# A change to a kernel

A Trainium2 kernel in raw Bass. Each change is traced through the code before it is run; then its result is given, and at the end why.

## The inputs

From the reference program:

~~~python
kernel_name = 'mk_gnn_ffn_d1_gnn_r8_7a94a8'
_drawn_inputs = setup_inputs
def setup_inputs(seed: int=0):
    np.random.seed(seed)
    _w = jnp.asarray
    def _rec_inputs():
        import jax
        import jax.numpy as jnp
        _gk = jax.random.key(seed)
        x = -0.0003713 + 1 * jax.random.normal(jax.random.fold_in(_gk, 1), (6250, 256), jnp.float32)
        src = jax.random.randint(jax.random.fold_in(_gk, 2), (100000,), 0, 6250, jnp.int32)
        dst = jnp.minimum((6250 * jax.random.uniform(jax.random.fold_in(_gk, 3), (100000,)) ** 2.0).astype(jnp.int32), 49999)
        _o = jnp.argsort(dst, stable=True)
        src = src[_o]
        dst = dst[_o]
        return (x, src, dst)
    x, src, dst = _rec_inputs()
    def _L0_gnn_setup():
        import jax, jax.numpy as jnp
        import numpy as np
        N, E, D_IN, D_OUT = (6250, 200000, 256, 256)
        key = jax.random.key(seed)
        k1, k2, k3, k4, k5, k6 = jax.random.split(key, 6)
        x = jax.random.normal(k1, (N, D_IN), dtype=jnp.float32)
        edge_index = jax.random.randint(k2, (2, E), 0, N, dtype=jnp.int64)
        s = 1.0 / np.sqrt(D_IN)
        W1 = jax.random.uniform(k3, (D_OUT, D_IN), minval=-s, maxval=s, dtype=jnp.float32)
        b1 = jax.random.uniform(k4, (D_OUT,), minval=-s, maxval=s, dtype=jnp.float32)
        W2 = jax.random.uniform(k5, (D_OUT, D_IN), minval=-s, maxval=s, dtype=jnp.float32)
        b2 = jax.random.uniform(k6, (D_OUT,), minval=-s, maxval=s, dtype=jnp.float32)
        return {'x': x, 'W1': W1, 'b1': b1, 'W2': W2, 'b2': b2, 'edge_index': edge_index}
    _L0_gnn_all = _L0_gnn_setup()
    _L0_gnn_in = {k: v for k, v in _L0_gnn_all.items() if k in ('W1', 'b1', 'W2', 'b2')}
    del _L0_gnn_all
    def _L0_ffn_setup():
        import jax, jax.numpy as jnp
        import numpy as np
        B, S, D, H, E, K = (8, 1024, 256, 1024, 8, 2)
        key = jax.random.key(seed)
        ks = jax.random.split(key, 7)
        s_in = 1.0 / np.sqrt(D)
        s_hid = 1.0 / np.sqrt(H)
        return {'x': jax.random.normal(ks[0], (B, S, D), dtype=jnp.float32), 'Wg': jax.random.uniform(ks[1], (E, D), jnp.float32, -s_in, s_in), 'bg': jax.random.uniform(ks[2], (E,), jnp.float32, -s_in, s_in), 'W1': jax.random.uniform(ks[3], (E, H, D), jnp.float32, -s_in, s_in), 'b1': jax.random.uniform(ks[4], (E, H), jnp.float32, -s_in, s_in), 'W2': jax.random.uniform(ks[5], (E, D, H), jnp.float32, -s_hid, s_hid), 'b2': jax.random.uniform(ks[6], (E, D), jnp.float32, -s_hid, s_hid)}
    _L0_ffn_all = _L0_ffn_setup()
    _L0_ffn_in = {k: v for k, v in _L0_ffn_all.items() if k in ('Wg', 'bg', 'W1', 'b1', 'W2', 'b2')}
    del _L0_ffn_all
    return {'x': x, 'src': src, 'dst': dst, 'L0_gnn_W1': _L0_gnn_in['W1'], 'L0_gnn_b1': _L0_gnn_in['b1'], 'L0_gnn_W2': _L0_gnn_in['W2'], 'L0_gnn_b2': _L0_gnn_in['b2'], 'L0_ffn_Wg': _L0_ffn_in['Wg'], 'L0_ffn_bg': _L0_ffn_in['bg'], 'L0_ffn_W1': _L0_ffn_in['W1'], 'L0_ffn_b1': _L0_ffn_in['b1'], 'L0_ffn_W2': _L0_ffn_in['W2'], 'L0_ffn_b2': _L0_ffn_in['b2']}
def setup_inputs(seed=0):
    import zlib
    import numpy as np
    out = dict(_drawn_inputs(seed))
    spreads = {}
    factors = {'L0_ffn_b1': 6.405, 'L0_ffn_b2': 5.036}
    for name, (base, spread) in spreads.items():
        noise = np.random.default_rng([zlib.crc32(name.encode()), seed]).standard_normal(out[name].shape)
        drawn = base * np.exp(spread * noise) if base else spread * noise
        out[name] = jnp.asarray(drawn.astype(out[name].dtype))
    for name, factor in factors.items():
        out[name] = (out[name] * factor).astype(out[name].dtype)
    return out
~~~

## The kernel

This version passes the check below. Parts that the changes do not touch are left out, as marked.

~~~python
from contextlib import ExitStack
import concourse.bass as bass
from concourse import mybir
ALU = mybir.AluOpType
ACT = mybir.ActivationFunctionType
AX = mybir.AxisListType
F32 = mybir.dt.float32
F16 = mybir.dt.float16
I32 = mybir.dt.int32
ENG = mybir.EngineType
P = 128
N = 6250
D = 256
DK = D // P
H = 1024
HB = H // P
E = 8
K = 2
EDGES = 100000
NT = -(-N // P)
TAIL = N - (NT - 1) * P
U = 7
NB = NT // U
NP = NT * P
W = D + 1
EPS = 1e-5
EP = 125
EC = EDGES // EP
COLS = [128, 176, 240, 256]
NG = len(COLS)
COL0 = [sum(COLS[:g]) for g in range(NG + 1)]
HALVES = 2
UNIT = HALVES * P
UNITS = [-(-EP * c // UNIT) for c in COLS]
UNIT0 = [sum(UNITS[:g]) for g in range(NG + 1)]
CH = [HALVES * u for u in UNITS]
SEGS = [-(-(u + NT - 1) // 8) * 8 for u in UNITS]
SEG0 = [sum(SEGS[:g]) for g in range(NG + 1)]
RUN = SEGS[0:NG - 1] + [UNITS[NG - 1] + NT - 1]
ALL = SEG0[NG - 1] + RUN[NG - 1]
# ... lines 41 to 48 stand in the diff
RT = [c // WIDE for c in COLS]
RT0 = [sum(RT[:g]) for g in range(NG + 1)]
OH0 = [2 * a for a in RT0]
PC = 8
BY_ACT = 4
FIRST_PLACED = (33, 50)
PT = [c // PC for c in COLS]
PT0 = [sum(PT[:g]) for g in range(NG + 1)]
OHB = 3
QUAD = 4
NPS = 4
YB = 12
AHEAD = 10
LAG = 2
def parts_of(span):
    a, b = 8 * span // 100, 42 * span // 100
    return (0, a), a + LAG + 1, (a + LAG + 2, b), b + LAG + 1, (b + LAG + 2, span)
COUNT, START, RANK, WHERE, PLACE = zip(*(parts_of(n - 16) for n in SEGS[0:NG - 1]))
TABLE = [(r[0] + 6, r[0] + 10, r[0] + 14, n - 15, n - 11, n - 7) for r, n in zip(RANK, SEGS)]
SELF = (4, 116)
FIRST = UNITS[NG - 1] - 3
DRAIN = FIRST + NT + 18
TINY = 1e-30
assert SELF[1] + 6 <= FIRST
UE = U * E
CHUNK = [0, 14, 35, 42, 49]
NCH = len(CHUNK) - 1
LATE = 35
TC = 7
RX = 3
NA = 10
RING3 = SEG0[NG - 1] + FIRST
RANKED = 32
LATE_BESIDE = {0: range(35, 37), 1: range(37, 42), 2: range(42, 47), 3: range(47, 49)}
TAKEN = (3, 8)
def bank_of(n):
    return n % NPS if n < RING3 else (n - RING3) % 3
def free_after(n):
    return n - NPS + 1 if n < RING3 else max(RING3, n - 3 + 1)
NOWHERE = 1 << 20
T = 128
TT = T // P
def most_blocks(n, buckets, size):
    return (n + buckets * (size - 1)) // size
TILES = most_blocks(K * N, E, T)
TILES += TILES % 2
SLOTS = TILES * T
SC = SLOTS // P
COLS_E = K * NT
TX = -(-COLS_E // TC)
FB = CHUNK[1]
COLS_A = K * FB
TA = COLS_A // TC
SB = SC - NA
assert NA * T + E * (T - 1) <= COLS_A * P and COLS_A % TC == 0 and NA % 2 == 0 and TT == 1
def scaled_before(g, c):
    return PT0[g] * PC + c - (PC - BY_ACT) * PT[0] if g else c // PC * BY_ACT + c % PC
class Count:
    def __init__(self):
        self.k = 0
    def value(self):
        return self.k
    def up(self):
        self.k += 1
        return self.k
def share(window, total, k):
    a, b = window
    if not a <= k < b:
        return range(0)
    return range(total * (k - a) // (b - a), total * (k - a + 1) // (b - a))
def gnn_moe(nc, x, src, dst, gw1t, gw2t, gb1, gb2, wgt, bg, w1, b1, w2, b2, out):
    ytab = nc.dram_tensor("ytab", [NP, D], F32, kind="Internal").ap()
    xtab = nc.dram_tensor("xtab", [NP + 1, D], F32, kind="Internal").ap()
    ptab = nc.dram_tensor("ptab", [K * NP, 1], F32, kind="Internal").ap()
    xtab_a = nc.dram_tensor("xtab_a", [FB * P + 1, D], F32, kind="Internal").ap()
    ptab_a = nc.dram_tensor("ptab_a", [COLS_A * P, 1], F32, kind="Internal").ap()
    with ExitStack() as ctx:
        def sb(name, shape, dt=F32):
            return ctx.enter_context(nc.sbuf_tensor(name, shape, dt))
        def sem(name):
            return ctx.enter_context(nc.semaphore(name))
        bank = [ctx.enter_context(nc.psum_tensor(f"bank{i}", [P, 512], F32)) for i in range(8)]
        rank_a, rank_b, placed, misc = bank[4:8]
        ident = sb("ident", [P, P])
        ones = sb("ones", [P, P])
        before = sb("before", [P, P])
        iota = sb("iota", [P, P + 1])
        iota_c = sb("iota_c", [P, 512], F16)
        zeros = sb("zeros", [P, P], F16)
        ones16 = sb("ones16", [P, P], F16)
        tri16 = sb("tri16", [P, P], F16)
        rem16 = sb("rem16", [P, P], F16)
        lanes16 = sb("lanes16", [P, P], F16)
        down = sb("down", [P, E])
        part = sb("part", [P, 3])
        node = sb("node", [P, NT, D])
        agg = sb("agg", [P, NT * W])
        agg3 = agg[:, :].rearrange("p (t w) -> p t w", w=W)
        xn = sb("xn", [P, U, D])
        total, less_mean, square = (sb(n, [P, NT]) for n in ("total", "less_mean", "square"))
        std = sb("std", [P, NT])
        rstd = sb("rstd", [P, NT])
        eps = sb("eps", [P, 1])
        rcnt = sb("rcnt", [P, NT])
        gw = sb("gw", [P, 2, DK, D])
        gb = sb("gb", [P, 2, D])
        gate_w = sb("gate_w", [P, DK, E])
        gate_b = sb("gate_b", [P, E])
        ROOM = 23100
        arena = sb("arena", [P, ROOM])
        room = [0]
        def take(n, dt=F32):
            a = room[0]
            room[0] += n
            assert room[0] <= ROOM
            v = arena[:, a:a + n]
            return v if dt is F32 else v.bitcast(dt)
        def take16(n):
# ... lines 167 to 172 stand in the diff
        val1_2 = take16(2 * COLS[0]).rearrange("p (c r) -> p c r", r=2)
        val2_2 = take16(2 * EC).rearrange("p (c r) -> p c r", r=2)
        shared = room[0]
        oh = [take16(2 * TH) for _ in range(OHB)]
        assert max(4 * CHMAX, 2 * TH) <= room[0] - shared
        excl = arena[:, shared:shared + 2 * TH]
        prod0 = take(2 + 2 * TH)
        prod = prod0[:, 2:2 + 2 * TH]
        pos_i, pos_t = (prod[:, k * 256:(k + 1) * 256].bitcast(I32) for k in range(2))
        got = [arena[:, shared + k * CHMAX:shared + (k + 1) * CHMAX].bitcast(I32) for k in range(4)]
        s0 = take(2 + 2 * TH)
        pos = take(max(COLS))
        pos_cq = take16(4 * max(COLS)).rearrange("p (k c r) -> p k c r", k=2, r=2)
        shared = room[0]
        ohq = [take16(P * PC).rearrange("p (u q) -> p u q", u=PC) for _ in range(2)]
        val = [take16(2 * P * PC).rearrange("p (u v q) -> p u v q", v=2, q=P) for _ in range(2)]
        ohc = [take16(CHMAX * PC).rearrange("p (u c) -> p u c", u=PC) for _ in range(2)]
        src_i, dst_i, tmp_i = (arena[:, shared + k * EC:shared + (k + 1) * EC].bitcast(I32) for k in range(3))
        assert shared + 3 * EC <= room[0]
        free_to = room[0]
        onehot16 = [take16(QUAD * HALVES * P).rearrange("p (k m) -> p k m", m=P) for _ in range(2)]
        onehot = [take(QUAD * HALVES * P).rearrange("p (k h m) -> p k h m", h=HALVES, m=P) for _ in range(2)]
        junk = [onehot[k // 8][:, k % 8 // 2, k % 2].bitcast(F16) for k in range(U)]
        rowidx = [take(CHMAX, I32) for _ in range(2)]
        lane2 = [take16(SMAX * HALVES * 2).rearrange("p (k h r) -> p k h r", h=HALVES, r=2) for _ in range(2)]
        offs, slot = ([take(SMAX, I32) for _ in range(2)] for _ in range(2))
        need = [take(SMAX // 2, I32) for _ in range(2)]
        until = [take(UMAX, I32) for _ in range(2)]
        unit, low, high, picked = (take(SMAX) for _ in range(4))
        lane_of = arena[:, room[0]:room[0] + HALVES * SMAX].rearrange("p (k h) -> p k h", h=HALVES)
        unit_i, slot_t = take(SMAX, I32), take(SMAX, I32)
        lane1 = take(CHMAX)
        laneT = take(HALVES * P).rearrange("p (h q) -> p h q", h=HALVES)
        own_b, step_b = take(P), take(P)
        ge_seg, ge_unit = take(SMAX), take(UMAX)
        c3 = [take(3) for _ in range(2)]
        floor_i = take(2, I32)
        floor_f = take(2)
        edge_b = take(2)
        room[0] = 0
        xnT4 = take(4 * D).rearrange("p (u d) -> p u d", d=D)
        ybuf = take(YB * D).rearrange("p (u d) -> p u d", d=D)
        room[0] = 0
        hT = take(HB * T).rearrange("p (k n) -> p k n", k=HB)
        xgT = take(2 * DK * T).rearrange("p (b k n) -> p b k n", b=2, k=DK)
        ysb = take(2 * TT * D).rearrange("p (b n d) -> p b n d", b=2, n=TT)
        assert room[0] <= free_from
        room[0] = free_from
        XT = 4
        turned = take(XT * D).rearrange("p (r d) -> p r d", d=D)
        junk2 = take16(2 * D).rearrange("p (r d) -> p r d", d=D)
        prodx_ge = take(max(NT * E, TILES * E // 2))
        score, prodx = (a.rearrange("p (t e) -> p t e", e=E) for a in (take(NT * E), prodx_ge[:, 0:NT * E]))
        sel = [take(NT * E).rearrange("p (t e) -> p t e", e=E) for _ in range(2)]
        both_of, incl_of = take(NT * E), take(NT * E)
        fresh_of = take16(NT * E)
        top = take(K * NT).rearrange("p (k t) -> p k t", k=K)
        ex, chosen = take(NT), take(NT)
        tot = take(NCH * E).rearrange("p (i e) -> p i e", e=E)
        below = take((NCH + 1) * E).rearrange("p (i e) -> p i e", e=E)
        less_mean_scaled = take(NT)
        tokpos = take(K * NT).rearrange("p (k t) -> p k t", k=K)
        tok_i = [turned[:, 0, :], turned[:, 1, :], turned[:, 2, :]]
        tok_i = [a[:, 0:K * NT].bitcast(I32) for a in tok_i]
        tok_c2, tok_q2, col2 = (take16(2 * COLS_E).rearrange("p (c r) -> p c r", r=2) for _ in range(3))
        late = take(1)
        tiles_i = [take(E, I32) for _ in range(2)]
        tiles_f, tiles_to, slot_of = take(E), take(E), take(E)
        base = take(NCH * E).rearrange("p (i e) -> p i e", e=E)
        ge = prodx_ge.bitcast(F16)[:, 0:TILES * E].rearrange("p (j e) -> p j e", e=E)
        ge_n = turned[:, 3, 0:TILES]
        gotx = [take(SC) for _ in range(2)]
        ohqx, ohqv = ([take16(TC * P).rearrange("p (u q) -> p u q", q=P) for _ in range(RX)] for _ in range(2))
        ohcx, ohcv = ([take16(TC * SC).rearrange("p (u c) -> p u c", c=SC) for _ in range(RX)] for _ in range(2))
        prob = take(K * NT).rearrange("p (k t) -> p k t", k=K)
        prob_a = take(COLS_A).rearrange("p (k t) -> p k t", k=K)
        consumed, base_a, limit = take(E), take(E), take(E)
        taken = both_of[:, 0:FB * E].rearrange("p (t e) -> p t e", e=E)
        tok_ai = [gotx[0][:, i * COLS_A:(i + 1) * COLS_A].bitcast(I32) for i in range(3)]
        ge_a = gotx[1].bitcast(F16)[:, 0:NA * E].rearrange("p (j e) -> p j e", e=E)
# ... lines 253 to 256 left out
        gstage, sstage, pstage = (take(2 * TT, I32).rearrange("p (b n) -> p b n", b=2) for _ in range(3))
        weight = take(2 * TT).rearrange("p (b n) -> p b n", b=2)
        prob_rows = take(P)
        assert room[0] <= free_to, (room[0], free_to)
        w1b = agg[:, 0:2 * DK * H].rearrange("p (b k h) -> p b k h", b=2, k=DK)
        a = 2 * DK * H
        w2b = agg[:, a:a + 2 * HB * D].rearrange("p (b k d) -> p b k d", b=2, k=HB)
        a += 2 * HB * D
        b2b = agg[:, a:a + 2 * D].rearrange("p (b d) -> p b d", b=2)
        a += 2 * D
        b1b = agg[:, a:a + 2 * HB].rearrange("p (b k) -> p b k", b=2)
        a += 2 * HB
        xg = agg[:, a:a + 2 * TT * D].rearrange("p (b n d) -> p b n d", b=2, n=TT)
        FREED = -(-a // W)
        FREED_X = -(-(a + 2 * TT * D) // W)
# ... lines 272 to 280 left out
        s_v = sem("vector_steps")
# ... lines 282 to 290 left out
        s_row = [sem(f"rows_in{r}") for r in range(RU)]
# ... lines 292 to 320 left out
        def hidden_bank(j, m):
            return bank[1 + (j * HB + m) % 3] if isinstance(j, int) and j < NA else bank[1 + m % 4]
# ... lines 323 to 331 left out
        def _(sp):
# ... lines 333 to 363 left out
            for v in range(UNIT0[NG]):
                sp.wait_ge(s_row[v % RU], 16 * HALVES * (v // RU + 1))
                sp.sem_inc(s_units)
                if v >= BACK:
                    free(v - BACK)
# ... lines 369 to 374 left out
            def weights(j, b, first):
                e = sp.value_load(texp[0:1, bass.ds(j, 1)], min_val=0, max_val=E - 1)
                new = 1
                if not first:
                    new = e != sp.value_load(texp[0:1, bass.ds(j - 2, 1)], min_val=0, max_val=E - 1)
                    sp.wait_ge(s_fh, (j - 1) * HB)
                    sp.wait_ge(s_fr, (j - 1) * HB)
# ... lines 382 to 409 left out
            for b in range(2):
                sp.wait_ge(s_sc2[b], 16 * TT * TILES // 2)
        @block.gpsimd
        def _(pool):
# ... lines 414 to 450 left out
            for g in G:
                pool.wait_ge(s_rowtab, g + 1)
                for k in range(UNITS[g]):
                    v = UNIT0[g] + k
                    if v >= RU:
                        pool.wait_ge(s_free, v - RU + 1)
                    for h in range(HALVES):
                        c = HALVES * k + h
                        pool.indirect_dma_start(out=rows[:, v % RU, h, 0:D], out_offset=None, in_=ytab[:, :],
                                                in_offset=bass.IndirectOffsetOnAxis(ap=rowidx[g % 2][:, c:c + 1], axis=0)).then_inc(s_row[v % RU], 16)
# ... lines 461 to 463 left out
            def fetch(j, b, wait):
# ... lines 465 to 469 left out
                for n in range(TT):
                    pool.indirect_dma_start(out=xg[:, b, n, :], out_offset=None, in_=table[:, :],
                                            in_offset=bass.IndirectOffsetOnAxis(ap=gstage[:, b, n:n + 1], axis=0)).then_inc(s_g2[b], 16)
            def fetch_weights(j, b):
# ... lines 474 to 476 left out
                for n in range(TT):
                    pool.indirect_dma_start(out=weight[:, b, n:n + 1], out_offset=None, in_=table[:, :],
                                            in_offset=bass.IndirectOffsetOnAxis(ap=pstage[:, b, n:n + 1], axis=0)).then_inc(s_pg[b], 16)
            def deliver(j, b, landed):
                pool.wait_ge(s_sst, j + 1)
                pool.wait_ge(s_fo, j + 1)
                if landed is not None:
                    pool.wait_ge(s_sc2[1 - b], 16 * TT * landed)
                pool.sem_inc(s_pass)
                for n in range(TT):
# ... lines 487 to 522 left out
        def _(act):
# ... lines 524 to 537 left out
            def keep_y(t):
                act.wait_ge(s_mm, t + 1)
                if t >= YB:
                    act.wait_ge(s_yst[t // 4 % 3], 16 * (t // YB))
                if t % U == 0:
                    act.wait_ge(s_rstd, t // U + 1)
                act.activation(ybuf[:, t % YB, :], bank[2 + t % 2][:, 0:D], ACT.Copy, scale=rstd[:, t:t + 1]).then_inc(s_y, 1)
# ... lines 545 to 654 left out
            def gstaging(j, b, wait):
                if wait:
                    act.wait_ge(s_ft, j - 1)
                act.activation(gstage[:, b], gidx[:, bass.ds(j * TT, TT)], ACT.Copy).then_inc(s_gst, 1)
            def pstaging(j, b, half):
                if half is not None:
                    act.wait_ge(s_pg[b], 16 * TT * half)
                act.activation(pstage[:, b], pidx[:, bass.ds(j * TT, TT)], ACT.Copy).then_inc(s_pst, 1)
# ... lines 663 to 675 left out
            def relu(j, b, half):
                act.wait_ge(s_w1[b], (half + 1) * 32)
                for m in range(HB):
                    act.wait_ge(s_fh, j * HB + m + 1)
                    if not (isinstance(j, int) and j == 0) and m == 0:
                        act.wait_ge(s_fy, j)
                    act.activation(hT[:, m, :], hidden_bank(j, m)[:, 0:T], ACT.Relu, bias=b1b[:, b, m:m + 1]).then_inc(s_fr, 1)
            def sstaging(j, b, half):
                if half is not None:
                    act.wait_ge(s_sc2[b], half * 16 * TT)
                act.activation(sstage[:, b], oidx[:, bass.ds(j * TT, TT)], ACT.Copy).then_inc(s_sst, 1)
# ... lines 687 to 731 left out
        def _(pe):
# ... lines 733 to 803 left out
            def y_part(t):
                if t < NT:
# ... lines 806 to 809 left out
                    for k in range(DK):
                        mm = pe.transpose(bank[t % 2][:, k * P:(k + 1) * P], row_of(t)[:, k * P:(k + 1) * P], ident[:, :])
                    mm.then_inc(s_tr, 1)
                if t >= 1:
# ... lines 814 to 819 left out
                    for k in range(DK):
                        mm = pe.matmul(bank[2 + m % 2][:, 0:D], xnT4[:, m % 4, k * P:(k + 1) * P], gw[:, 1, k, :],
                                       start=(k == 0), stop=(k == DK - 1))
                    mm.then_inc(s_mm, 1)
            pe.wait_ge(s_w2t, 16)
            for k in range(DK):
                mm = pe.matmul(bank[3][:, 0:D], ones[:, :], gw[:, 1, k, :], start=(k == 0), stop=(k == DK - 1))
# ... lines 827 to 843 left out
            def self_part(t):
                if t < NT:
                    if t >= 2:
                        pe.wait_ge(s_xT1, t - 1)
                    for k in range(DK):
                        mm = pe.transpose(bank[4 + t % 2][:, k * P:(k + 1) * P], row_of(t)[:, k * P:(k + 1) * P], ident[:, :])
                    mm.then_inc(s_tr1, 1)
                if 1 <= t <= NT:
# ... lines 852 to 857 left out
                    for k in range(DK):
                        mm = pe.matmul(bank[6 + m % 2][:, 0:D], turned[:, m % XT, k * P:(k + 1) * P], gw[:, 0, k, :],
                                       start=(k == 0), stop=(k == DK - 1))
                    mm.then_inc(s_mm1, 1)
            def weight_sums():
                pe.wait_ge(s_w, 16 * 7)
                for k in range(DK):
                    pe.matmul(bank[6][:, 0:D], ones[:, :], gw[:, 0, k, :], start=(k == 0), stop=(k == DK - 1))
                for k in range(DK):
                    mm = pe.matmul(bank[7][:, 0:E], ones[:, :], gate_w[:, k, :], start=(k == 0), stop=(k == DK - 1))
                mm.then_inc(s_w1s, 1)
            def turned_h(t):
# ... lines 870 to 874 left out
                for k in range(DK):
                    mm = pe.transpose(bank[4 + t % 2][:, k * P:(k + 1) * P], row_of(t)[:, k * P:(k + 1) * P], ident[:, :])
                mm.then_inc(s_tr2, 1)
            def gates(t):
# ... lines 879 to 885 left out
                for k in range(DK):
                    mm = pe.matmul(bank[6 + i % 2][:, u * E:(u + 1) * E], turned[:, t % XT, k * P:(k + 1) * P], gate_w[:, k, :],
                                   start=(k == 0), stop=(k == DK - 1))
# ... lines 889 to 947 left out
            for g in G:
                for k in range(RUN[g]):
# ... lines 950 to 953 left out
                    if k % 16 == 0:
                        m = min(16, SEGS[g] - k)
                        at = loaded(ENG.PE, slot[g % 2], k, m, (RU - 1) * HALVES * W)
# ... lines 957 to 977 left out
            def turn(j, b, half, first):
                pe.wait_ge(s_g2[b], (half + 1) * 16 * TT)
                if not first:
                    pe.wait_ge(s_fx, j)
                for k in range(DK):
                    for n in range(TT):
                        mm = pe.transpose(bank[0][:, k * T + n * P:k * T + (n + 1) * P], xg[:, b, n, k * P:(k + 1) * P], ident[:, :])
                mm.then_inc(s_ft, 1)
            def hidden(j, b, half):
                pe.wait_ge(s_fx, j + 1)
                pe.wait_ge(s_w1[b], (half + 1) * 32)
                for m in range(HB):
                    if not isinstance(j, int) or j >= NA:
                        pe.wait_ge(s_fr, j * HB + m - 3)
                    elif j * HB + m >= 3:
                        pe.wait_ge(s_fr, j * HB + m - 2)
                    for k in range(DK):
                        mm = pe.matmul(hidden_bank(j, m)[:, 0:T], w1b[:, b, k, m * P:(m + 1) * P], xgT[:, b, k, :],
                                       start=(k == 0), stop=(k == DK - 1))
                    mm.then_inc(s_fh, 1)
            def output(j, b, half, first):
# ... lines 999 to 1005 left out
                for n in range(TT):
                    for m in range(HB):
                        if n == 0:
                            pe.wait_ge(s_fr, j * HB + m + 1)
                        mm = pe.matmul(out_bank(j, b)[:, n * D:(n + 1) * D], hT[:, m, n * P:(n + 1) * P], w2b[:, b, m, :],
                                       start=(m == 0), stop=(m == HB - 1))
# ... lines 1012 to 1046 left out
        def _(v):
# ... lines 1048 to 1140 left out
            def segment_units(s):
# ... lines 1142 to 1153 left out
                step(v.tensor_scalar(slot_t[0:1, 0:n], unit_i[0:1, 0:n], RU - 1, None, ALU.bitwise_and))
# ... lines 1155 to 1213 left out
            v.scalar_tensor_tensor(out=gw[:, 1], in0=bank[3][:, 0:D].rearrange("p (a n) -> p a n", a=1).to_broadcast([P, DK, D]),
# ... lines 1215 to 1264 left out
            def centred_weights():
                v.wait_ge(s_w1s, 1)
                v.scalar_tensor_tensor(out=gw[:, 0], in0=bank[6][:, 0:D].rearrange("p (a n) -> p a n", a=1).to_broadcast([P, DK, D]),
                                       scalar=-1.0 / D, in1=gw[:, 0], op0=ALU.mult, op1=ALU.add).then_inc(s_w1c, 1)
                v.scalar_tensor_tensor(out=gate_w[:, :, :], in0=bank[7][:, 0:E].rearrange("p (a n) -> p a n", a=1).to_broadcast([P, DK, E]),
# ... lines 1270 to 1384 left out
            def first_tiles(n):
# ... lines 1386 to 1402 left out
                if n == 4:
                    begun(v.tensor_scalar(slot_of, tiles_to, float(T), None, ALU.mult))
# ... lines 1405 to 1407 left out
                    step(v.tensor_scalar(consumed, consumed, float(T), None, ALU.mult))
# ... lines 1409 to 1497 left out
            def totals_read():
                v.wait_ge(s_sums, 2)
                step(v.tensor_tensor(tiles_f, bank[4][:, 0:E], consumed, ALU.subtract))
                step(v.tensor_scalar(tiles_i[0], tiles_f, float(T - 1), None, ALU.add))
# ... lines 1502 to 1505 left out
                step(v.tensor_scalar(slot_of, tiles_to, float(T), -1.0, ALU.mult, ALU.add))
# ... lines 1507 to 1534 left out
            def copy_xT(j, b, first):
                v.wait_ge(s_ft, j + 1)
                if not first:
                    v.wait_ge(s_fh, (j - 1) * HB)
                v.tensor_copy(xgT[:, b].rearrange("p k n -> p (k n)"), bank[0][:, 0:DK * T]).then_inc(s_fx, 1)
            def copy_out(j, b, half, first):
                v.wait_ge(s_fy, j + 1)
                v.wait_ge(s_w2[b], (half + 1) * 32)
                if not first:
                    v.wait_ge(s_sc2[b], half * 16 * TT)
                v.tensor_tensor(ysb[:, b], out_bank(j, b)[:, 0:TT * D].rearrange("p (n d) -> p n d", d=D),
                                b2b[:, b:b + 1, :].to_broadcast([P, TT, D]), ALU.add).then_inc(s_fb, 1)
                v.wait_ge(s_fb, j + 1)
                v.wait_ge(s_pg[b], (half + 1) * 16 * TT)
# ... lines 1549 to 1589 left out
def kernel(**inputs):
# ... lines 1591 to 1595 left out
    arrays = {
        "x": a["x"], "src": a["src"], "dst": a["dst"],
        "gw1t": cont(a["L0_gnn_W1"].T), "gw2t": cont(a["L0_gnn_W2"].T), "gb1": a["L0_gnn_b1"], "gb2": a["L0_gnn_b2"],
        "wgt": cont(a["L0_ffn_Wg"].T.reshape(DK, P, E).transpose(1, 0, 2)).reshape(P, DK * E),
        "bg": a["L0_ffn_bg"],
        "w1": cont(a["L0_ffn_W1"].reshape(E, H, DK, P).transpose(0, 3, 2, 1)).reshape(E, P, DK * H),
        "b1": cont(a["L0_ffn_b1"].reshape(E, HB, P).transpose(0, 2, 1)),
        "w2": cont(a["L0_ffn_W2"].reshape(E, D, HB, P).transpose(0, 3, 2, 1)).reshape(E, P, HB * D),
# ... lines 1604 to 1611 left out
~~~

## The check

Each version is built for the chip and then run in the instruction-level simulator with its race detector on. The run must end, and the outputs must be finite and agree with the reference within bounds. A version can fail by a data race, a semaphore race, a deadlock, NaN or inf, wrong values, a read of memory that it has not written, or a refusal by the build. The simulator fills memory that was never written with NaN and refuses most reads of bytes that still belong to an earlier tile.

## Change 1, to the kernel above

~~~diff
--- before.py
+++ after.py
@@ -41,8 +41,8 @@
 CHMAX, UMAX, SMAX = max(CH), max(UNITS), max(SEGS)
 COUNTS = 1023
 assert SEG0[NG] <= COUNTS
-RU = 8
-BACK = 4
+RU = 4
+BACK = 2
 WIDE = 16
 BW = NT + 1
 TH = WIDE // 2 * BW
@@ -167,6 +167,7 @@
             return take(-(-n // 2), F16)[:, 0:n]
         rows_flat = take(RU * HALVES * W)
         rows = rows_flat.rearrange("p (r h w) -> p r h w", h=HALVES, w=W)
+        room[0] = max(room[0], HB * T + 2 * DK * T + 2 * TT * D)
         free_from = room[0]
         val1 = take(EC)
         blk2 = take16(2 * EC).rearrange("p (c r) -> p c r", r=2)
~~~

### Trace

1. The diff, in order.
 - `RU = 8` becomes 4 and `BACK = 4` becomes 2. This touches the `rows` ring, the `s_row` semaphores, the `slot` mask, the register bound on PE and the `s_free` waits.
 - `rows_flat` has RU * HALVES * W words, so it shrinks.
 - A new line raises `room[0]` to at least `HB * T + 2 * DK * T + 2 * TT * D` before `free_from` is taken. The smaller `rows_flat` moves every arena tile after `free_from`.

2. Ring protocol. The pool waits `s_free >= v - RU + 1` before gathering unit v. The first wait is at v = 4, for 1. SP at unit v waits `s_row[v % RU]` for 32 * (v // 4 + 1), and then calls `free(v - BACK)`.
 - Does gather 4 wait on something that needs gather 4? Unit 0 is freed in SP's iteration 2, which needs only gathers 0 to 2.
 - In the middle, gather 100 needs `s_free` at 97. That is unit 96, freed in iteration 98. Two units of slack remain, so no cycle forms in the printed lines. The body of `free` is left out.

3. Semaphore sharing. Could gathers v and v + 4 both be in flight on `s_row[v % 4]`? Gather v + 4 needs v freed, which happens in iteration v + 2, after SP waited for v's full 32. Each count is therefore reached by one unit's two gathers only. This closes on `sp.wait_ge(s_row[v % RU], ...)`.

4. Slot numbers. `slot_t` is `unit_i` AND `RU - 1` = 3, which is a correct modulo for 4. The PE bound `(RU - 1) * HALVES * W` is 3 * 514 = 1542. The last slot ends at word 2056, inside `rows_flat`.

5. Arena start. Before, `rows_flat` had 8 * 2 * 257 = 4112 words, so `free_from` was 4112. Now it has 2056. The new line's floor is 8 * 128 + 2 * 2 * 128 + 2 * 256 = 1024 + 512 + 512 = 2048, so max gives 2056. `free_from` is 2056.

6. Overlays at word 0. The last one, `hT`, `xgT` and `ysb`, is 2048 words, and `assert room[0] <= free_from` holds by 8 words. The earlier one is `xnT4 = take(4 * D)`, words 0 to 1024, and `ybuf = take(YB * D)`, 12 * 256 = 3072 words, so 1024 to 4096. Does any check bound it? The next line is `room[0] = 0`, and only the last overlay meets the assert. Previously 4096 fitted under 4112. Now 4096 passes 2056 by 2040 words.

7. What stands at 2056 to 4096:
 - `val1 = take(EC)`: 2056 to 2856.
 - `blk2`, 1600 fp16 values: 2856 to 3656.
 - `val1_2`, 256 fp16 values: 3656 to 3784.
 - `val2_2`, 1600 fp16 values: 3784 to 4584.
 `ybuf` slot u occupies 1024 + 256u to 1280 + 256u. Slot 3 ends at 2048 and is safe. Slot 4 is 2048 to 2304 and enters `val1`. Slots 5 to 10 cover the rest of `val1`, then `blk2` and `val1_2`. Slot 11 ends at 4096, inside `val2_2`.

8. Who writes these slots? `keep_y(t)` runs `act.activation(ybuf[:, t % YB, :], ...)`. At t = 0 to 3 it stays below 2056. At t = 4 it writes columns of `val1`, at t = 11 `val2_2`, and at t = 48 slot 0 again. Its waits are `s_mm`, `s_yst` when t >= 12, and `s_rstd` when t % 7 is 0. These order it behind the matmul, the store of the old slot and the variance.

9. Could those waits also cover the edge arrays? `val1`, `blk2` and the value pairs are sized by all 800 edge columns (`val1_2` by group 0's 128), so they serve the counting, ranking and placing work. For groups 1 to 3 that work is windowed into the segment runs by `COUNT`, `RANK` and `PLACE`, which come after the y table that `ytab` gathers read. The arrays must thus be live beyond the y phase if they are filled early, and group 0's own work precedes its gathers. The lines that fill and read them are left out. None of `keep_y`'s printed waits names their producers or readers. The engines are unsynchronized except through semaphores, as the Trainium skill's architecture overview states, so queue position supplies nothing across engines.

10. Arena end. All tiles after `free_from` start 2056 words earlier, so ROOM gains space. `free_to` and `free_from` shift equally, so `room[0] <= free_to` keeps its margin. The new operands keep the dtype and partition form of the old ones.

11. Weighing. The ring itself holds. The fault is `ybuf` lying over the edge arrays, with ACT's writes and the y stores unordered against their use. Corrupted values would follow as well, but the race detector should meet the unordered accesses first. The unseen lines could only shift this towards wrong values.

Verdict before the run: it fails with a data race (chance of passing: 4 in 100).

### Result

The version failed with a data race.

~~~text
RaceCondition: Single-core race (core 0)
WRITE(arena) without proper synchronization with prior op WRITE(arena) which is Activation instruction #31, but this WRITE is only synchronized with Activation instructions through #21.
Prior Instruction I-7191 : ACT Activation wait:S[linear_done]>=5 out=[dt.float32@arena_set+2048:[[23100, 128], [1, 256]]] in=[dt.float32@bank2_set:[[512, 128], [1, 256]], 0, dt.float32@rstd_set+4:[[49, 128], [1, 1]], 0] func=ActivationFunctionType.Copy  update:S[y_copied]++1
Current Instruction I-26163 : DVE TensorScalarPtr wait:S[vector_steps]>=11 out=[dt.float32@arena_set+2056:[[23100, 125], [1, 800]]] in=[dt.int32@arena_set+9756:[[23100, 125], [1, 800]], 1] op0=AluOpType.add reverse0=False op1=AluOpType.bypass reverse1=False apply_transpose=False is_tensor_scalar_addr=False is_scalar_tensor_tensor=False is_tensor_tensor_scan=False negate_second_output=False  update:S[vector_steps]++1
~~~

## Trying a fix

Steps 7 and 8 found this: ACT I-7191 writes `ybuf` slot 4 at word 2048, DVE I-26163 writes `val1` at 2056 and is synchronized only through Activation #21, not #31. The repair must extend the added floor over the `xnT4` and `ybuf` overlay, `(4 + YB) * D` words.

~~~diff
--- before.py
+++ after.py
@@ -168,5 +168,5 @@
         rows_flat = take(RU * HALVES * W)
         rows = rows_flat.rearrange("p (r h w) -> p r h w", h=HALVES, w=W)
-        room[0] = max(room[0], HB * T + 2 * DK * T + 2 * TT * D)
+        room[0] = max(room[0], (4 + YB) * D, HB * T + 2 * DK * T + 2 * TT * D)
         free_from = room[0]
         val1 = take(EC)
~~~

The floor becomes 16 * 256 = 4096, so `val1` starts where `ybuf` ends. Both overlays at word 0 lie below `free_from`. Later tiles start 16 words earlier than in the passing kernel, so the arena and `free_to` margin still fit. The four-slot ring and `BACK = 2` stay. The remaining risk is the left-out `free` and PE waits: if PE reports segments in groups wider than two units, the short lag could deadlock. Passing is more likely. Chance of passing: 79 in 100.

The patched version passed the check.

The pass confirms that a floor of 4096 words separates `ybuf` from `val1` and that four slots with `BACK = 2` complete in the simulator; the patched version was not run on a chip. The feared deadlock, a guess at left-out lines, did not occur. The patch cures the fault by placement and adds no wait. It gives back 2040 of the 2056 words that the smaller ring freed. The old `HB * T` sum in `max` is now redundant.

## Why change 1 failed

Engines run in parallel and are ordered only through semaphores, as the Trainium skill's architecture overview states, so two engines' writes to shared bytes need a wait or separate words. Before the change, the 4112-word `rows_flat` kept the 4096-word overlay clear of the edge arrays.

On a chip the bytes are shared and unordered in the same way. Whether a given run corrupts data was not tested.

The trace in hindsight. The trace's verdict was right. Steps 6 to 8 decided it, and the message shows the slot and the array that they name. Step 7 is incomplete: `val2_2` starts at 3784, so slot 10, words 3584 to 3840, also reaches it, which "Slots 5 to 10 cover the rest of `val1`, then `blk2` and `val1_2`" omits. Step 9 rested on left-out producers and readers; the result settles that at least one DVE write to `val1` is unordered against the ACT write. The pass of the patched version bears out the ring reasoning of steps 2 to 4, as far as the check reaches.

To carry over. When a change shrinks a tile that sets where later arena tiles begin, recompute the end of every overlay laid from word 0, not only the one that an assert bounds.
